# A change to a kernel

A Trainium2 kernel in raw Bass. Each change is traced through the code before it is run; then its result is given, and at the end why.

## The inputs

From the reference program:

~~~python
kernel_name = 'mk_adaln_d1_jaxref_r4_db5dc2'
_drawn_inputs = setup_inputs
def setup_inputs(seed: int=0):
    np.random.seed(seed)
    _w = jnp.asarray
    def _L0_attn_setup():
        import jax, jax.numpy as jnp
        import numpy as np
        NEG_INF = -1e+30
        key = jax.random.key(seed)
        k1, k2, k3 = jax.random.split(key, 3)
        B, S, D, H = (4, 512, 256, 16)
        dk = D // H
        x = jax.random.normal(k1, (B, S, D), dtype=jnp.float32)
        bound = 1.0 / np.sqrt(D)
        W_qkv = jax.random.uniform(k2, (3, H, dk, D), dtype=jnp.float32, minval=-bound, maxval=bound)
        W_o = jax.random.uniform(k3, (D, H * dk), dtype=jnp.float32, minval=-bound, maxval=bound)
        return {'x': x, 'W_qkv': W_qkv, 'W_o': W_o}
    _L0_attn_in = _L0_attn_setup()
    def _L0_ffn_setup():
        import jax, jax.numpy as jnp
        import numpy as np
        N_EMBD = 256
        EXPERT_SIZES = [(4, 256), (4, 512)]
        TOP_K = 2
        B, S = (1, 512)
        WIDTHS = []
        for count, size in EXPERT_SIZES:
            WIDTHS += [size] * count
        OFFSETS = np.concatenate([[0], np.cumsum(WIDTHS)]).astype(np.int64)
        E = len(WIDTHS)
        TOTAL_W = int(OFFSETS[-1])
        MAX_W = max(WIDTHS)
        def _stack_experts(w1, w2):
            W1e, W2e = ([], [])
            for e in range(E):
                off, wd = (int(OFFSETS[e]), WIDTHS[e])
                pad = MAX_W - wd
                W1e.append(jnp.pad(w1[:, off:off + wd], ((0, 0), (0, pad))))
                W2e.append(jnp.pad(w2[off:off + wd, :], ((0, pad), (0, 0))))
            return (jnp.stack(W1e), jnp.stack(W2e))
        key = jax.random.key(seed)
        k1, k2, k3, k4 = jax.random.split(key, 4)
        x = jax.random.normal(k1, (B, S, N_EMBD), jnp.float32)
        router_w = jax.random.normal(k2, (E, N_EMBD), jnp.float32) * 0.02
        w1 = jax.random.truncated_normal(k3, -3.0, 3.0, (N_EMBD, TOTAL_W), jnp.float32) * 0.02
        w2 = jax.random.truncated_normal(k4, -3.0, 3.0, (TOTAL_W, N_EMBD), jnp.float32) * 0.02
        return {'x': x, 'router_w': router_w, 'w1': w1, 'w2': w2}
    _L0_ffn_in = _L0_ffn_setup()
    _L0_c = _w((lambda *s: np.random.randn(*s).astype(np.float32) * 0.05)(4, 256))
    _L0_wmod = _w((lambda *s: np.random.randn(*s).astype(np.float32) * 0.05)(256, 6 * 256) * 256 ** (-0.5))
    _d = {'L0_attn_x': _L0_attn_in['x'], 'L0_attn_W_qkv': _L0_attn_in['W_qkv'], 'L0_attn_W_o': _L0_attn_in['W_o'], 'L0_ffn_router_w': _L0_ffn_in['router_w'], 'L0_ffn_w1': _L0_ffn_in['w1'], 'L0_ffn_w2': _L0_ffn_in['w2'], 'L0_c': _L0_c, 'L0_wmod': _L0_wmod}
    _x0 = _d['L0_attn_x']
    _d['L0_attn_x'] = jax.random.normal(jax.random.fold_in(jax.random.key(seed), 1), (4, 2048, 256), dtype=_x0.dtype)
    del _x0
    return _d
def setup_inputs(seed=0):
    import zlib
    import numpy as np
    out = dict(_drawn_inputs(seed))
    spreads = {}
    factors = {'L0_attn_W_qkv': 8.0,
     'L0_attn_W_o': 8.0,
     'L0_ffn_router_w': 7.796,
     'L0_ffn_w1': 7.461,
     'L0_ffn_w2': 6.823,
     'L0_c': 5.581,
     'L0_wmod': 5.455}
    for name, (base, spread) in spreads.items():
        noise = np.random.default_rng([zlib.crc32(name.encode()), seed]).standard_normal(out[name].shape)
        drawn = base * np.exp(spread * noise) if base else spread * noise
        out[name] = jnp.asarray(drawn.astype(out[name].dtype))
    for name, factor in factors.items():
        out[name] = (out[name] * factor).astype(out[name].dtype)
    return out
~~~

## The kernel

This version passes the check below. Parts that the changes do not touch are left out, as marked.

~~~python
from contextlib import ExitStack
from dataclasses import dataclass
from typing import Any
import concourse.bass as bass
from concourse import mybir
F32 = mybir.dt.float32
F32R = mybir.dt.float32r
BF16 = mybir.dt.bfloat16
I32 = mybir.dt.int32
ALU = mybir.AluOpType
ACT = mybir.ActivationFunctionType
AX = mybir.AxisListType
P = 128
B, S, D, H = 4, 2048, 256, 16
DK = D // H
T = B * S
KK = D // P
TB = 512
TT = TB // P
NBLK = T // TB
BPB = S // TB
# ... lines 22 to 24 left out
HG = 4
NG = B * H // HG
QT = S // P
PARTS = 3
STACK = 6 * DK
VW = 2 * DK
WIDTHS = [256] * 4 + [512] * 4
E = len(WIDTHS)
# ... lines 33 to 36 left out
UNITS = [(j, kt, max(0, kt - TT * j) * P) for j in range(BPB) for kt in range(TT * (j + 1))]
NU = len(UNITS)
# ... lines 39 to 63 left out
TURN = NU - 4
def chunk_plan():
    steps = [(n, k) for n in range(NU) for k in range(POINTS)]
# ... lines 67 to 70 left out
    span, total = sum(main_cost[n] for n, _ in early + late), sum(chunk_cost)
    ahead, share = 0, 0
    while share * span < total * sum(main_cost[n] for n, _ in late):
        share += chunk_cost[ahead]
        ahead += 1
    plan = [[] for _ in range(POINTS * NU)]
    for part, order in ((early, range(ahead, NC)), (late, range(ahead))):
        c, done, spent = order.start, 0, 0
        part_span, part_total = sum(main_cost[n] for n, _ in part), sum(chunk_cost[c] for c in order)
# ... lines 80 to 84 left out
                c += 1
        assert c == order.stop
    return ahead, plan
# ... lines 88 to 99 stand in the diff
    for g in range(NG):
# ... lines 101 to 118 stand in the diff
        def _(sp):
            for s in counts[0::4]:
                sp.sem_inc(s, FIRST)
# ... lines 122 to 139 left out
def adaln_layer(nc, x, wqkv_t, wo_t, rw_t, w1, w2, c_t, wmod, out):
    q_parts = nc.dram_tensor("q_parts", (D, PARTS, T), BF16, kind="Internal").ap()
    k_parts = nc.dram_tensor("k_parts", (D, PARTS, T), BF16, kind="Internal").ap()
    v_ones = nc.dram_tensor("v_ones", (T, H * VW), F32, kind="Internal").ap()
    contexts = nc.dram_tensor("contexts", (H * VW, T), F32, kind="Internal").ap()
    dens = nc.dram_tensor("dens", (NBLK, H, TB), F32, kind="Internal").ap()
    inverses = nc.dram_tensor("inverses", (NBLK, H, TB), F32, kind="Internal").ap()
    rows_out = nc.dram_tensor("rows_out", (E * CAP + TB, ROW), F32, kind="Internal").ap()
    acc = nc.dram_tensor("acc", (T + TB, D), F32, kind="Internal").ap()
    with ExitStack() as whole:
        def sb(name, shape, dt=F32, at=whole):
            return at.enter_context(nc.sbuf_tensor(name, shape, dt))
# ... lines 152 to 159 left out
        def bank(n, count=1):
# ... lines 161 to 169 left out
        keep = Keep(before=sb("before", [P, P]), ones=sb("ones_b", [P, P]), lower=sb("lower", [P, E, E]),
                    upto=sb("upto", [P, E, E]), token=sb("token", [P, T // P], I32), first_i=sb("first_i", [P, E], I32),
                    first=sb("first", [P, E]), used=sb("used", [P, E]), mod_rows=sb("mod_rows", [P, B, 2, D]),
                    gate_inv=sb("gate_inv", [P, B, D]), masks=sem("masks"))
# ... lines 174 to 178 left out
        attend(nc, sb, sem, bank, x, q_parts, k_parts, v_ones, contexts, dens, inverses, rows_out, acc,
# ... lines 180 to 184 left out
def block1(nc, sb_, sem, sems, counts, bank, x, wqkv_t, wo_t, rw_t, c_t, wmod, q_parts, k_parts, v_ones,
           wo_s, rw_s, ident, mod_t, gates, w_in):
    with ExitStack() as own:
        def sb(name, shape, dt=F32):
            return sb_(name, shape, dt, own)
# ... lines 190 to 218 left out
        rooted, inverted = sems("rooted"), sems("inverted")
# ... lines 220 to 225 left out
        with nc.Block() as block:
            @block.sync
            def _(sp):
# ... lines 229 to 246 left out
                for p in range(2):
                    sp.wait_ge(stored[p], FIRST + 16 * 5 * NBLK // 2)
# ... lines 249 to 267 left out
            def _(act):
# ... lines 269 to 276 left out
                nc.scalar.activation(wqkv_hi[:, :, :], wqkv_s[:, :, :], ACT.Copy).then_inc(wqkv_split, 1)
                act.wait_ge(ones_set, 2)
                def part_1(p, i, o):
# ... lines 280 to 282 left out
                    nc.scalar.activation(parts[p][:, o, 0, :], bank(2 + o), ACT.Copy).then_inc(part1[p], 1)
                def part_2(p, i, o):
                    act.wait_ge(rest1[p], FIRST + 4 * i + o + 1)
                    nc.scalar.activation(parts[p][:, o, 1, :], rest[:, o, :], ACT.Copy).then_inc(part2[p], 1)
                def values(p, i, half):
                    act.wait_ge(v_mm[p], FIRST + 2 * i + half + 1)
                    nc.scalar.activation(
                        vt[p][:, 2 * half:2 * half + 2, :, 0:DK],
                        bank(6 + half).rearrange("p (t h c) -> p t h c", t=2, h=H), ACT.Copy).then_inc(v_done[p], 1)
                def high_parts(p, i):
                    for k in range(KK):
                        act.wait_ge(ht_done[p], FIRST + KK * i + k + 1)
                        nc.scalar.activation(ht_hi[p][:, k, :], ht[p][:, k, :], ACT.Copy).then_inc(ht_high[p], 1)
# ... lines 296 to 325 left out
            def _(dve):
# ... lines 327 to 329 left out
                nc.vector.reciprocal(ce[:, :, :], ce[:, :, :]).then_inc(c_steps, 1)
# ... lines 331 to 365 left out
                def normalise(p, i):
                    dve.wait_ge(rooted[p], FIRST + i + 1)
                    nc.vector.reciprocal(rstd[p][:, :], rstd[p][:, :]).then_inc(inverted[p], 1)
                    dve.wait_ge(inverted[p], FIRST + i + 1)
# ... lines 370 to 500 left out
class Choice:
    def __init__(self, sb, name, places=1):
        self.gate_e = sb(f"gate_e_{name}", [P, TT, E])
# ... lines 504 to 547 left out
    def count(self, nc, tile, keep):
# ... lines 549 to 573 left out
def attend(nc, sb_, sem, bank, x, q_parts, k_parts, v_ones, contexts, dens, inverses, rows_out, acc,
           wo_s, rw_s, ident, mod_t, gates, w_in, keep, arena, w1, w2, w1_raw, w2_raw, raw_in, tiles):
    with ExitStack() as own:
        def sb(name, shape, dt=F32):
            return sb_(name, shape, dt, own)
        heads = arena[0:STACK + PARTS, :].bitcast(BF16)
        qs = heads[:, 0:HR * S].rearrange("p (r s) -> p r s", r=HR)
        qh = [qs[:, r, :] for r in range(HR)]
        kh = [heads[:, (HR + r) * S:(HR + r + 1) * S] for r in range(HR)]
        vs = [sb(f"vs{p}", [P, QT, HG, VW]) for p in range(2)]
        probs = [sb(f"probs{k}", [P, HG, TB]) for k in range(PB)]
# ... lines 585 to 588 left out
        maxima = [sb(f"maxima{p}", [P, HG, QT]) for p in range(2)]
        early = sb("early", [P, HG, QT, (S - 1) // CW])
        early_max = sb("early_max", [P, HG, QT])
        neg = [sb(f"neg{p}", [HG * QT, PARTS, P], BF16) for p in range(2)]
        neg_rest = sb("neg_rest", [HG * QT, P])
# ... lines 594 to 600 stand in the diff
        stats = sb("stats_b", [P, TT, 6])
        mv = sb("mv_b", [P, TT, 2])
        rstd = sb("rstd_b", [P, TT])
        choice = Choice(sb, "a")
# ... lines 605 to 617 left out
        heads_in = [sem(f"heads_in{r}") for r in range(HR)]
        v_in = [sem(f"v_in{p}") for p in range(2)]
        max_mm, max_done, max_all, max_t = sem("max_mm"), sem("max_done"), sem("max_all"), sem("max_t")
        neg_done, neg_in = sem("neg_done"), sem("neg_in")
        s_mm, exp_done, pv_mm, ctx_done = sem("s_mm"), sem("exp_done"), sem("pv_mm"), sem("ctx_done")
        ctx_stored = [sem(f"ctx_stored{k}") for k in range(2)]
        mod_mm, mod_steps = sem("modb_mm"), sem("modb_steps")
        sums_in, inverted, inverse_out = sem("sums_in"), sem("sums_inverted"), sem("inverse_out")
# ... lines 626 to 630 left out
        r_steps, count_mm, placed, used_done = sem("r_steps"), sem("count_mm"), sem("placed"), sem("used_done")
        over_done, over_out, sent = sem("over_done"), sem("over_out"), sem("sent")
        raw_zero, table_steps = sem("raw_zero"), sem("table_steps")
# ... lines 634 to 640 stand in the diff
        def slot_bank(kind, g, k):
            return bank(4 + SLOT[kind, g, k] % MS)
        with nc.Block() as block:
            def fetch(engine, n, done):
                cols = slice(n * TB, (n + 1) * TB)
                if n:
                    engine.wait_ge(h2_done, TT * n)
                    engine.wait_ge(over_out, 16 * n)
                else:
                    engine.wait_ge(mod_steps, 2 + B)
                for k in range(KK):
                    heads = slice(k * H // KK, (k + 1) * H // KK)
                    engine.dma_start(num[:, k, :], contexts[heads.start * VW:heads.stop * VW, cols].rearrange(
                        "(h c) t -> h c t", c=VW)[:, 0:DK, :]).then_inc(done, 16)
                    engine.dma_start(den[:, k, :], inverses[n][heads, :].unsqueeze(1).to_broadcast(
                        [H // KK, DK, TB])).then_inc(done, 16)
                engine.dma_start(xres[:, :, :], x[cols, :].rearrange("(t p) d -> p t d", p=P)
                                    ).then_inc(done, 16)
            @block.sync
            def _(sp):
                def load(a):
                    g, h = divmod(a, HG)
                    b, hg = divmod(g, NG // B)
                    if a >= HR:
                        sp.wait_ge(s_mm, NS * ((a - HR) // HG + 1))
                    rows = slice((hg * HG + h) * DK, (hg * HG + h + 1) * DK)
                    toks = slice(b * S, (b + 1) * S)
                    for side, src, same in ((qh[a % HR], q_parts, False), (kh[a % HR], k_parts, True)):
                        for r0, n, other in ((0, 3, 0), (3 * DK, 2, 1), (5 * DK, 1, 2)):
# ... lines 670 to 673 left out
                            sp.dma_start(side[r0:r0 + n * DK, :], s).then_inc(heads_in[a % HR], 16)
                def load_v(g):
                    b, hg = divmod(g, NG // B)
                    if g >= 2:
                        sp.wait_ge(pv_mm, NU * (g - 1))
                    src = v_ones[b * S:(b + 1) * S, hg * (HG * VW):(hg + 1) * (HG * VW)]
                    sp.dma_start(vs[g % 2][:, :, :, :].rearrange("p t h c -> p t (h c)"),
                                 src.rearrange("(t p) c -> p t c", p=P)).then_inc(v_in[g % 2], 16)
                def store(g, j):
                    b, hg = divmod(g, NG // B)
                    sp.wait_ge(ctx_done, BPB * g + j + 1)
                    sp.dma_start(contexts[hg * P:(hg + 1) * P, b * S + j * TB:b * S + (j + 1) * TB],
                                 ctx_out[j % 2][:, :]).then_inc(ctx_stored[j % 2], 16)
                    sp.dma_start(dens[b * BPB + j, hg * HG:(hg + 1) * HG, :],
# ... lines 688 to 709 stand in the diff
                    sp.wait_ge(s_mm, NS * NG)
                    sp.wait_ge(raw_zero, 2)
                    for k in range(KK):
# ... lines 713 to 719 left out
                for a in range(HG):
                    load(a)
                load_v(0)
                for a in range(HG, HR):
# ... lines 724 to 726 left out
                for g in range(NG):
                    for a in range(HG * g + HR - HG, HG * (g + 1) + HR - HG):
                        if HR <= a < HG * NG:
                            load(a)
                    if g:
# ... lines 732 to 739 stand in the diff
                            late_inverses(NBLK - BPB + j)
                            fetch(sp, NBLK - BPB + j, late_ctx_in)
                    if g + 1 < NG:
                        put_neg(g + 1)
                store(NG - 1, BPB - 1)
                late_inverses(NBLK - 1)
                fetch(sp, NBLK - 1, late_ctx_in)
                load_weights()
                for k in range(2):
                    sp.wait_ge(ctx_stored[k], 32 * NG * BPB // 2)
            @block.gpsimd
            def _(pool):
# ... lines 752 to 756 left out
                for r in range(HR):
                    pool.wait_ge(tables_set, 2 + r)
                    nc.gpsimd.memset(kh[r][STACK:STACK + PARTS, :], 1.0).then_inc(tables_set, 1)
                pool.wait_ge(tables_set, 2 + HR)
                nc.gpsimd.memset(row[:, :, :], 0.0).then_inc(tables_set, 1)
                nc.gpsimd.iota(empty_id[:, :], [[P, TT]], T, 1).then_inc(tables_set, 1)
                pool.wait_ge(tables_set, 4 + HR)
                nc.gpsimd.tensor_copy(row[:, :, D + E:D + E + 1].bitcast(I32), empty_id[:, :].unsqueeze(2)).then_inc(tables_set, 1)
                pool.wait_ge(tables_set, 5 + HR)
# ... lines 766 to 784 left out
                for i in range(FILLS):
                    if i >= 2:
                        pool.wait_ge(empty_out[i % 2], 16 * (i // 2) + 16 * TT * (1 - i % 2))
                    nc.gpsimd.dma_start(rows_out[i * TB:(i + 1) * TB, :].rearrange("(t p) c -> p t c", p=P),
# ... lines 789 to 805 stand in the diff
                                          keep.token[:, n * TT:(n + 1) * TT].unsqueeze(2)).then_inc(token_done, 1)
                def send(n):
# ... lines 808 to 810 left out
                    for t in range(TT):
                        for c in range(2):
                            nc.gpsimd.indirect_dma_start(
                                rows_out[:, :], bass.IndirectOffsetOnAxis(ap=choice.place[:, c, t:t + 1], axis=0),
                                row[:, t, :], None).then_inc(sent, 16)
                def store_over(n):
                    pool.wait_ge(over_done, n + 1)
# ... lines 818 to 825 stand in the diff
                    store_over(n)
                for n in LATE:
                    name_tokens(n)
                    store_over(n)
                    if n == NBLK - 1:
                        pool.wait_ge(s_mm, NS * NG)
# ... lines 832 to 834 left out
                pool.wait_ge(sent, 128 * NBLK)
                pool.wait_ge(over_out, 16 * NBLK)
            @block.scalar
            def _(act):
                def context(g, j):
                    act.wait_ge(pv_mm, NU * g + UNITS_TO[j])
                    if 2 * g + j // 2:
                        act.wait_ge(ctx_stored[j % 2], 32 * (2 * g + j // 2))
                    nc.scalar.activation(ctx_out[j % 2][:, :], bank(3), ACT.Copy).then_inc(ctx_done, 1)
                def root(n):
                    act.wait_ge(var_done, (2 * TT + 1) * (n + 1))
# ... lines 846 to 858 stand in the diff
                        if (u, h) == (u0 + 4, 2):
                            root(n)
                        for k in range(KK):
                            if (u, h) == (u0 + 6, 2 + k):
                                turned(n, k)
# ... lines 864 to 870 stand in the diff
                        for h in range(HG):
                            if h == 2 and u == LAG - 1 and g:
# ... lines 873 to 875 left out
                            at = HG * u + h
                            if g == NG - 1:
                                late(u, h)
                            elif n >= 0:
                                if at == SCORES_TO[DEVIATION] + 6:
                                    root(n)
                                for k in range(KK):
                                    if at == SCORES_TO[TRANSPOSE[k]] + 1:
                                        turned(n, k)
                                if at == SCORES_TO[ROUTE] + 1:
                                    router_exp(n)
                            s = NS * g + HG * u + h
# ... lines 888 to 890 left out
                context(NG - 1, BPB - 1)
                for u in range(NU, LATE[NBLK - 1] + 8):
                    for h in range(HG):
                        late(u, h)
            @block.vector
            def _(dve):
# ... lines 897 to 901 left out
                def chunk(g, c):
# ... lines 903 to 907 left out
                    tile = slot_bank("chunk", g, c)[:, 0:w]
# ... lines 909 to 915 left out
                def turn(g):
# ... lines 917 to 920 left out
                    dve.wait_ge(max_all, 2 * g + 1)
                    nc.vector.tensor_tensor(maxima[p][:, :, :], maxima[p][:, :, :], early_max[:, :, :], ALU.max
# ... lines 923 to 929 stand in the diff
                    nc.vector.scalar_tensor_tensor(out=neg_rest[:, :], in0=m, scalar=-1.0, in1=neg[p][:, 0, :],
                                                   op0=ALU.mult, op1=ALU.subtract).then_inc(neg_done, 1)
                    dve.wait_ge(neg_done, 4 * g + 2)
                    nc.vector.tensor_copy(neg[p][:, 1, :], neg_rest[:, :]).then_inc(neg_done, 1)
                    dve.wait_ge(neg_done, 4 * g + 3)
                    nc.vector.tensor_tensor(neg[p][:, 2, :], neg_rest[:, :], neg[p][:, 1, :], ALU.subtract
                                            ).then_inc(neg_done, 1)
                def widen():
                    for w in range(2):
                        nc.vector.tensor_copy(work[w][:, :].rearrange("p (k n) -> p k n", n=P),
                                              mod_t[:, 2 + w, :, :].rearrange("p k b -> p (k b)").unsqueeze(2).to_broadcast(
                                                  [P, KK * B, P])).then_inc(mod_steps, 1)
                def mod_row(b):
                    dve.wait_ge(mod_mm, b + 1)
                    nc.vector.tensor_copy(keep.mod_rows[:, b, :, :], slot_bank("mod", 1, b).rearrange(
                        "p (w d) -> p w d", w=2)).then_inc(mod_steps, 1)
                def gate_inverse(b):
                    nc.vector.reciprocal(keep.gate_inv[:, b, :], gates[:, b, D:2 * D]).then_inc(mod_steps, 1)
                def first_places():
                    dve.wait_ge(keep.masks, 10)
# ... lines 950 to 961 stand in the diff
                    else:
                        dve.wait_ge(late_ctx_in, 16 * (2 * KK + 1) * (n - EARLY_BLOCKS + 1))
                    nc.vector.tensor_tensor(num[:, :, :], num[:, :, :], den[:, :, :], ALU.mult).then_inc(ctx_norm, 1)
                def gate_attention(n, half):
                    dve.wait_ge(o_mm, 2 * n + half + 1)
# ... lines 967 to 973 stand in the diff
                    dve.wait_ge(gated_done, 2 * n + half + 1)
                    ts = slice(2 * half, 2 * half + 2)
# ... lines 976 to 996 left out
                def modulate(n):
                    dve.wait_ge(rooted, n + 1)
                    nc.vector.reciprocal(rstd[:, :], rstd[:, :]).then_inc(rstd_done, 1)
# ... lines 1000 to 1007 left out
                def over_gate(n):
                    if n == 0:
                        dve.wait_ge(mod_steps, 2 + 2 * B)
# ... lines 1011 to 1015 left out
                def count(n):
                    dve.wait_ge(count_mm, n + 1)
# ... lines 1018 to 1024 stand in the diff
                        gate_attention(n, half)
                    for half in range(2):
                        residual(n, half)
                    statistics(n)
                    deviation(n)
# ... lines 1030 to 1037 stand in the diff
                    choice.share(nc, dve, n, RS, r_steps, row)
                    count(n)
                def entry(step, ins):
# ... lines 1041 to 1047 stand in the diff
                                widen()
                            if c in MOD:
                                mod_row(MOD.index(c))
                            if c in GATE_INVERSE:
                                gate_inverse(GATE_INVERSE.index(c))
# ... lines 1053 to 1060 stand in the diff
                                gate_attention(n, PROJECT.index(c))
                            if c in RESIDUAL:
                                residual(n, RESIDUAL.index(c))
                            if c == STATISTICS:
                                statistics(n)
                            if c == DEVIATION:
                                deviation(n)
                            if c == CENTRE:
                                centre(n)
                            if c == MODULATE:
                                modulate(n)
                            if c == PROBABILITY:
                                dve.wait_ge(r_exp, n + 1)
                                choice.compare(nc, dve, n, RS, r_steps, keep)
                            if c == RANK:
                                choice.order(nc, dve, n, RS, r_steps, keep)
                            if c == SHARE:
                                choice.share(nc, dve, n, RS, r_steps, row)
                            if c == COUNT:
                                count(n)
                            if c == OVER:
# ... lines 1082 to 1088 stand in the diff
                entry(1, nc.vector.tensor_tensor(need[:, :], keep.used[:, :], keep.first[:, :], ALU.subtract))
                entry(2, nc.vector.tensor_scalar(need[:, :], need[:, :], float(TB - 1), None, ALU.add))
                entry(3, nc.vector.tensor_copy(need_i[:, :], need[:, :]))
# ... lines 1092 to 1110 left out
            def _(pe):
                pe.wait_ge(tables_set, 2 + HR)
                pe.wait_ge(mask_set, 3)
                pe.wait_ge(w_in, 32)
                def take(kind, g, k):
                    slot = SLOT[kind, g, k]
                    if slot >= MS:
                        pe.wait_ge(*freed(slot - MS))
                    return bank(4 + slot % MS)
                def max_chunk(g, c):
                    h, t, k0, w, _ = CHUNKS[c]
                    a = HG * g + h
                    if c == 0 or CHUNKS[c - 1][0] != h:
                        pe.wait_ge(heads_in[a % HR], 96 * (a // HR + 1))
                    tile = take("chunk", g, c)
                    nc.tensor.matmul(tile[:, 0:w], qh[a % HR][0:STACK, t * P:(t + 1) * P],
                                     kh[a % HR][0:STACK, k0:k0 + w], start=True, stop=True).then_inc(max_mm, 1)
                def max_turn(g):
                    pe.wait_ge(max_all, 2 * (g + 1))
                    nc.tensor.transpose(take("turn", g, 0)[0:HG * QT, 0:P],
                                        maxima[g % 2][:, :, :].rearrange("p h t -> p (h t)"), ident[:, :]
                                        ).then_inc(max_t, 1)
                def mod_rows(b):
                    tile = take("mod", 1, b)
                    pe.wait_ge(mod_steps, 2)
                    for w in range(2):
                        for k in range(KK):
                            mm = nc.tensor.matmul(tile[:, w * D + k * P:w * D + (k + 1) * P],
                                                  work[w][:, (k * B + b) * P:(k * B + b + 1) * P], ident[:, :],
# ... lines 1140 to 1146 stand in the diff
                            mm = nc.tensor.matmul(tile[:, t * D:(t + 1) * D],
                                                  num[:, k, (2 * half + t) * P:(2 * half + t + 1) * P], wo_s[:, k, :],
# ... lines 1149 to 1161 stand in the diff
                            mm = nc.tensor.matmul(tile[:, t * E:(t + 1) * E], h2t[:, k, t * P:(t + 1) * P],
# ... lines 1163 to 1174 stand in the diff
                        if c in PROJECT:
                            project(n, PROJECT.index(c))
                        if c in TRANSPOSE:
                            transposes(n, TRANSPOSE.index(c))
                        if c == ROUTE:
                            route(n)
                        if c == COUNT:
                            count(n)
                    max_chunk(g, c)
                def late(u, k):
                    for n, u0 in LATE.items():
                        for half in range(2):
                            if (u, k) == (u0 + 1, 1 + 2 * half):
                                project(n, half)
                        for half in range(KK):
                            if (u, k) == (u0 + 6, 1 + half):
                                transposes(n, half)
                        if (u, k) == (u0 + 7, 1):
                            route(n)
                        if (u, k) == (u0 + 9, 1):
                            count(n)
                def score(g, u, h):
# ... lines 1197 to 1203 stand in the diff
                                          qh[a % HR][:, j * TB + q0:(j + 1) * TB], start=True, stop=not DIAG[u])
                    if DIAG[u]:
# ... lines 1206 to 1208 left out
                def p_v(g, u):
# ... lines 1210 to 1214 left out
                    pe.wait_ge(exp_done, NS * g + HG * (u + 1))
                    for h in range(HG):
# ... lines 1217 to 1220 left out
                def step(g):
                    def chunks(n):
                        if g == NG - 1:
                            late(*divmod(n, POINTS))
                            return
                        for c in PLAN[n]:
                            if n < POINTS * TURN:
                                stream(g + 1, c)
                            elif g + 2 < NG:
# ... lines 1230 to 1258 left out
def experts(nc, sb_, sem, bank, rows_out, acc, ident, w1_raw, w2_raw, raw_in, tiles):
    with ExitStack() as own:
        def sb(name, shape, dt=F32):
            return sb_(name, shape, dt, own)
# ... lines 1263 to 1283 left out
        with nc.Block() as block:
# ... lines 1285 to 1331 left out
            def _(act):
# ... lines 1333 to 1349 left out
                def high_rows(i):
                    p = i % 2
                    for k in range(KK):
# ... lines 1353 to 1355 left out
                        nc.scalar.activation(h_hi[p][:, k, :], bank(6 + k), ACT.Copy).then_inc(g_hi, 1)
                def weigh(i):
# ... lines 1358 to 1362 left out
                    for t in range(TT):
                        nc.scalar.activation(y[p][:, t, :], bank(2 + 2 * p + t // 2)[:, (t % 2) * D:(t % 2 + 1) * D],
                                             ACT.Copy, scale=share[i % 3][:, t:t + 1]).then_inc(y_done, 1)
# ... lines 1366 to 1370 left out
                def high_hidden(q):
# ... lines 1372 to 1374 left out
                    nc.scalar.activation(hid_hi[q % HB][:, :], hid[q % HB][:, :], ACT.Copy).then_inc(hi_done, 1)
# ... lines 1376 to 1510 left out
def gate_out(nc, sb_, sem, acc, gates, out):
    with ExitStack() as own:
# ... lines 1513 to 1516 left out
        with nc.Block() as block:
# ... lines 1518 to 1535 left out
            def _(sp):
                for n in range(NBLK):
                    load(sp, n)
                sp.wait_ge(out_done, 16 * NBLK)
# ... lines 1540 to 1577 left out
~~~

## The check

Each version is built for the chip and then run in the instruction-level simulator with its race detector on. The run must end, and the outputs must be finite and agree with the reference within bounds. A version can fail by a data race, a semaphore race, a deadlock, NaN or inf, wrong values, a read of memory that it has not written, or a refusal by the build. The simulator fills memory that was never written with NaN and refuses most reads of bytes that still belong to an earlier tile.

## Change 1, to the kernel above

~~~diff
--- before.py
+++ after.py
@@ -88,12 +88,12 @@
 AHEAD, PLAN = chunk_plan()
 HR = 9
 FILLS = (E * CAP + TB) // TB
-LATE = {NBLK - 5: 2, NBLK - 4: 12, NBLK - 3: 21, NBLK - 2: 31, NBLK - 1: NU + 1}
+LATE = {NBLK - 4: 10, NBLK - 3: 20, NBLK - 2: 30, NBLK - 1: NU + 1}
 EARLY_BLOCKS = NBLK - len(LATE)
 WIDEN, MOD, GATE_INVERSE, FIRST_PLACES = 20, (30, 34, 38, 42), (60, 80, 100, 120), 140
-INVERT, CONTEXT, PROJECT, RESIDUAL, STATISTICS, DEVIATION = 32, 50, (56, 60), (66, 70), 75, 79
-CENTRE, MODULATE, TRANSPOSE, ROUTE, PROBABILITY, RANK = 84, 90, (97, 101), 110, 120, 123
-SHARE, COUNT, OVER = 126, 136, 146
+INVERT, CONTEXT, PROJECT, RESIDUAL, STATISTICS, DEVIATION = 36, 54, (60, 64), (70, 74), 79, 83
+CENTRE, MODULATE, TRANSPOSE, ROUTE, PROBABILITY, RANK = 88, 94, (101, 105), 113, 123, 126
+SHARE, COUNT, OVER = 129, 138, 148
 SCORES_TO = {c: HG * (n // POINTS) + (1, 2, 2, 3, 4)[n % POINTS] for n, cs in enumerate(PLAN) for c in cs}
 def psum_stream():
     uses = []
@@ -101,18 +101,20 @@
         for c in range(NC):
             if g == 1 and c in MOD:
                 uses.append(("mod", g, MOD.index(c)))
-            if g > BPB:
+            if g >= BPB:
                 for kind, at in (("project", PROJECT), ("transpose", TRANSPOSE), ("route", (ROUTE,)), ("count", (COUNT,))):
                     if c in at:
                         uses.append((kind, g, at.index(c)))
             uses.append(("chunk", g, c))
         uses.append(("turn", g, 0))
     for n in LATE:
-        uses += [(kind, n + BPB + 1, k) for kind, k in (("project", 0), ("project", 1), ("transpose", 0),
+        uses += [(kind, n + BPB, k) for kind, k in (("project", 0), ("project", 1), ("transpose", 0),
                                                          ("transpose", 1), ("route", 0), ("count", 0))]
     return uses
 STREAM = psum_stream()
 SLOT = {use: n for n, use in enumerate(STREAM)}
+def neg_stores(g):
+    return sum(PARTS if HG * m % HR <= HR - HG else 2 * PARTS for m in range(g + 1))
 def count_from_first(nc, counts):
     with nc.Block() as block:
         @block.sync
@@ -594,7 +596,7 @@
         ctx_out = [sb(f"ctx_out{k}", [P, TB]) for k in range(2)]
         empty_id = sb("empty_id", [P, TT], I32)
         work = [sb(f"work{k}", [P, KK * TB]) for k in range(4)]
-        sums = sb("sums", [P, BPB * H * TB // P])
+        sums = sb("sums", [P, H * TB // P])
         num, den, h2t = (w[:, :].rearrange("p (k t) -> p k t", k=KK) for w in work[0:3])
         centred, over, gated, xres = (w[:, :].rearrange("p (t d) -> p t d", t=TT) for w in work)
         row = sb("row", [P, TT, ROW])
@@ -634,7 +636,7 @@
         late_sums_in, late_inverse_out, late_ctx_in = sem("late_sums_in"), sem("late_inverse_out"), sem("late_ctx_in")
         def freed(slot):
             kind, g, k = STREAM[slot]
-            n = g - BPB - 1
+            n = g - BPB
             return {"chunk": (max_done, NC * g + k + 1), "turn": (neg_done, 4 * g + 2), "mod": (mod_steps, 2 + k + 1),
                     "project": (gated_done, 2 * n + k + 1), "transpose": (h2t_done, KK * n + k + 1),
                     "route": (r_exp, n + 1), "count": (used_done, n + 3)}[kind]
@@ -688,22 +690,23 @@
                                  ctx_out[j % 2][DK:P:VW, :]).then_inc(ctx_stored[j % 2], 16)
                 def put_neg(g):
                     sp.wait_ge(neg_done, 4 * (g + 1))
-                    for h in range(HG):
+                    first = HG * g % HR
+                    run = min(HG, HR - first)
+                    for h0, r0, heads in ((0, first, run), (run, 0, HG - run))[0:1 if run == HG else 2]:
                         for n in range(PARTS):
-                            sp.dma_start(qh[(HG * g + h) % HR][STACK + n:STACK + n + 1, :].rearrange(
-                                "a (t c) -> a t c", c=P), neg[g % 2][h * QT:(h + 1) * QT, n, :]).then_inc(neg_in, 16)
+                            sp.dma_start(qs[STACK + n:STACK + n + 1, r0:r0 + heads, :].rearrange("a h (t c) -> a (h t) c", c=P),
+                                         neg[g % 2][h0 * QT:(h0 + heads) * QT, n, :]).then_inc(neg_in, 16)
                 def late_inverses(n):
-                    i = n - (NBLK - BPB)
-                    for k in range(2):
-                        sp.wait_ge(ctx_stored[k], 32 * (2 * (NG - 1) + (n % BPB + 2 - k) // 2))
+                    i, j = n - EARLY_BLOCKS, n % BPB
+                    sp.wait_ge(ctx_stored[j % 2], 32 * (2 * (NG - 1) + j // 2 + 1))
                     if i:
                         sp.wait_ge(late_inverse_out, 16 * i)
                     else:
-                        sp.wait_ge(inverse_out, 16 * (B - 1))
-                    sp.dma_start(sums[:, 0:H * TB // P], dens[n].rearrange("h (c t) -> (h c) t", t=H * TB // P)
+                        sp.wait_ge(inverse_out, 16 * n)
+                    sp.dma_start(sums[:, :], dens[n].rearrange("h (c t) -> (h c) t", t=H * TB // P)
                                  ).then_inc(late_sums_in, 16)
-                    sp.wait_ge(inverted, B - 1 + i + 1)
-                    sp.dma_start(inverses[n].rearrange("h (c t) -> (h c) t", t=H * TB // P), sums[:, 0:H * TB // P]
+                    sp.wait_ge(inverted, n + 1)
+                    sp.dma_start(inverses[n].rearrange("h (c t) -> (h c) t", t=H * TB // P), sums[:, :]
                                  ).then_inc(late_inverse_out, 16)
                     sp.wait_ge(late_inverse_out, 16 * (i + 1))
                 def load_weights():
@@ -732,8 +735,6 @@
                         store(g - 1, BPB - 1)
                         if g + 1 < NG:
                             load_v(g + 1)
-                    if g + 1 == NG:
-                        fetch(sp, NBLK - BPB - 1, late_ctx_in)
                     for j in range(BPB - 1):
                         store(g, j)
                         if g + 1 == NG:
@@ -789,17 +790,17 @@
                                         row[:, :, :]).then_inc(empty_out[i % 2], 16)
                 for k in range(2):
                     pool.wait_ge(empty_out[k], 16 * ((FILLS + 1 - k) // 2) + 16 * TT * (1 - k))
-                def inverses_of(b):
-                    for k in range(2):
-                        pool.wait_ge(ctx_stored[k], 64 * (NG // B) * (b + 1))
-                    if b:
-                        pool.wait_ge(inverse_out, 16 * b)
-                    nc.gpsimd.dma_start(sums[:, :], dens[b * BPB:(b + 1) * BPB].rearrange(
-                        "n h (c t) -> (n h c) t", t=BPB * H * TB // P)).then_inc(sums_in, 16)
-                    pool.wait_ge(inverted, b + 1)
-                    nc.gpsimd.dma_start(inverses[b * BPB:(b + 1) * BPB].rearrange(
-                        "n h (c t) -> (n h c) t", t=BPB * H * TB // P), sums[:, :]).then_inc(inverse_out, 16)
-                    pool.wait_ge(inverse_out, 16 * (b + 1))
+                def inverses_of(n):
+                    g, j = BPB * (n // BPB + 1) - 1, n % BPB
+                    pool.wait_ge(ctx_stored[j % 2], 32 * (2 * g + j // 2 + 1))
+                    if n:
+                        pool.wait_ge(inverse_out, 16 * n)
+                    nc.gpsimd.dma_start(sums[:, :], dens[n].rearrange("h (c t) -> (h c) t", t=H * TB // P)
+                                        ).then_inc(sums_in, 16)
+                    pool.wait_ge(inverted, n + 1)
+                    nc.gpsimd.dma_start(inverses[n].rearrange("h (c t) -> (h c) t", t=H * TB // P), sums[:, :]
+                                        ).then_inc(inverse_out, 16)
+                    pool.wait_ge(inverse_out, 16 * (n + 1))
                 def name_tokens(n):
                     pool.wait_ge(sent, 128 * n)
                     nc.gpsimd.tensor_copy(row[:, :, D + E:D + E + 1].bitcast(I32),
@@ -818,8 +819,7 @@
                     nc.gpsimd.dma_start(acc[n * TB:(n + 1) * TB, :].rearrange("(t p) d -> p t d", p=P),
                                         over[:, :, :]).then_inc(over_out, 16)
                 for n in range(EARLY_BLOCKS):
-                    if n % BPB == 0:
-                        inverses_of(n // BPB)
+                    inverses_of(n)
                     fetch(pool, n, ctx_in)
                     name_tokens(n)
                     send(n)
@@ -846,13 +846,13 @@
                     nc.scalar.activation(rstd[:, :], rstd[:, :], ACT.Sqrt).then_inc(rooted, 1)
                 def turned(n, k):
                     act.wait_ge(t_mm, KK * n + k + 1)
-                    nc.scalar.activation(h2t[:, k, :], slot_bank("transpose", n + BPB + 1, k), ACT.Copy
+                    nc.scalar.activation(h2t[:, k, :], slot_bank("transpose", n + BPB, k), ACT.Copy
                                          ).then_inc(h2t_done, 1)
                 def router_exp(n):
                     act.wait_ge(r_mm, n + 1)
                     if n:
                         act.wait_ge(r_steps, RS * n)
-                    nc.scalar.activation(choice.gate_e[:, :, :], slot_bank("route", n + BPB + 1, 0)[:, 0:TT * E].rearrange(
+                    nc.scalar.activation(choice.gate_e[:, :, :], slot_bank("route", n + BPB, 0)[:, 0:TT * E].rearrange(
                         "p (t e) -> p t e", e=E), ACT.Exp, scale=-1.0).then_inc(r_exp, 1)
                 def late(u, h):
                     for n, u0 in LATE.items():
@@ -864,7 +864,7 @@
                         if (u, h) == (u0 + 7, 2):
                             router_exp(n)
                 for g in range(NG):
-                    n = g - BPB
+                    n = g - BPB + 1
                     for u, (j, kt, q0) in enumerate(UNITS):
                         if NU * g + u >= PB:
                             act.wait_ge(pv_mm, NU * g + u - PB + 1)
@@ -923,7 +923,7 @@
                                             ).then_inc(max_all, 1)
                     dve.wait_ge(max_t, g + 1)
                     if g >= 2:
-                        dve.wait_ge(neg_in, 16 * HG * PARTS * (g - 1))
+                        dve.wait_ge(neg_in, 16 * neg_stores(g - 2))
                     m = slot_bank("turn", g, 0)[0:HG * QT, 0:P]
                     nc.vector.tensor_scalar(neg[p][:, 0, :], m, -1.0, None, ALU.mult).then_inc(neg_done, 1)
                     dve.wait_ge(neg_done, 4 * g + 1)
@@ -950,12 +950,12 @@
                     nc.vector.tensor_copy(keep.first[:, :], keep.first_i[:, :]).then_inc(used_done, 1)
                     dve.wait_ge(used_done, 1)
                     nc.vector.tensor_copy(keep.used[:, :], keep.first[:, :]).then_inc(used_done, 1)
-                def invert(b):
-                    dve.wait_ge(sums_in, 16 * (b + 1))
+                def invert(n):
+                    if n < EARLY_BLOCKS:
+                        dve.wait_ge(sums_in, 16 * (n + 1))
+                    else:
+                        dve.wait_ge(late_sums_in, 16 * (n - EARLY_BLOCKS + 1))
                     nc.vector.reciprocal(sums[:, :], sums[:, :]).then_inc(inverted, 1)
-                def late_invert(n):
-                    dve.wait_ge(late_sums_in, 16 * (n - (NBLK - BPB) + 1))
-                    nc.vector.reciprocal(sums[:, 0:H * TB // P], sums[:, 0:H * TB // P]).then_inc(inverted, 1)
                 def normalise_contexts(n):
                     if n < EARLY_BLOCKS:
                         dve.wait_ge(ctx_in, 16 * (2 * KK + 1) * (n + 1))
@@ -967,7 +967,7 @@
                     if n:
                         dve.wait_ge(r_mm, n)
                     nc.vector.tensor_tensor(gated[:, 2 * half:2 * half + 2, :],
-                                            slot_bank("project", n + BPB + 1, half).rearrange("p (t d) -> p t d", d=D),
+                                            slot_bank("project", n + BPB, half).rearrange("p (t d) -> p t d", d=D),
                                             gates[:, n // BPB, 0:D].unsqueeze(1).to_broadcast([P, 2, D]),
                                             ALU.mult).then_inc(gated_done, 1)
                 def residual(n, half):
@@ -1018,7 +1018,7 @@
                     if n:
                         dve.wait_ge(sent, 128 * n)
                     choice.put(nc, dve, n, RS, r_steps, used_done, n + 3, placed,
-                               slot_bank("count", n + BPB + 1, 0), keep)
+                               slot_bank("count", n + BPB, 0), keep)
                 def late(n):
                     normalise_contexts(n)
                     for half in range(2):
@@ -1030,8 +1030,8 @@
                     centre(n)
                     modulate(n)
                     over_gate(n)
-                    if n + 1 < NBLK:
-                        late_invert(n + 1)
+                    if n + 2 < NBLK:
+                        invert(n + 1)
                     dve.wait_ge(r_exp, n + 1)
                     choice.compare(nc, dve, n, RS, r_steps, keep)
                     choice.order(nc, dve, n, RS, r_steps, keep)
@@ -1041,7 +1041,7 @@
                     ins.then_inc(table_steps, 1)
                     dve.wait_ge(table_steps, step + 1)
                 for g in range(NG):
-                    n = g - BPB - 1
+                    n = g - BPB
                     for c in range(NC):
                         if g == 1:
                             if c == WIDEN:
@@ -1053,8 +1053,8 @@
                             if c == FIRST_PLACES:
                                 first_places()
                         if n >= 0:
-                            if c == INVERT and n % BPB == 0:
-                                invert(n // BPB)
+                            if c == INVERT:
+                                invert(n)
                             if c == CONTEXT:
                                 normalise_contexts(n)
                             if c in PROJECT:
@@ -1082,7 +1082,10 @@
                                 over_gate(n)
                         chunk(g, c)
                     turn(g)
+                invert(EARLY_BLOCKS)
                 for n in LATE:
+                    if n == NBLK - 1:
+                        invert(n)
                     late(n)
                 entry(0, nc.vector.tensor_copy(tile_f[:, :], tile_i[:, :]))
                 dve.wait_ge(used_done, NBLK + 2)
@@ -1140,7 +1143,7 @@
                                                   start=True, stop=True)
                     mm.then_inc(mod_mm, 1)
                 def project(n, half):
-                    tile = take("project", n + BPB + 1, half)
+                    tile = take("project", n + BPB, half)
                     pe.wait_ge(ctx_norm, n + 1)
                     for t in range(2):
                         for k in range(KK):
@@ -1149,13 +1152,13 @@
                                                   start=(k == 0), stop=(k == KK - 1))
                     mm.then_inc(o_mm, 1)
                 def transposes(n, k):
-                    tile = take("transpose", n + BPB + 1, k)
+                    tile = take("transpose", n + BPB, k)
                     pe.wait_ge(h2_done, TT * (n + 1))
                     for t in range(TT):
                         mm = nc.tensor.transpose(tile[:, t * P:(t + 1) * P], row[:, t, k * P:(k + 1) * P], ident[:, :])
                     mm.then_inc(t_mm, 1)
                 def route(n):
-                    tile = take("route", n + BPB + 1, 0)
+                    tile = take("route", n + BPB, 0)
                     pe.wait_ge(h2t_done, KK * (n + 1))
                     for t in range(TT):
                         for k in range(KK):
@@ -1163,12 +1166,12 @@
                                                   rw_s[:, k, :], start=(k == 0), stop=(k == KK - 1))
                     mm.then_inc(r_mm, 1)
                 def count(n):
-                    tile = take("count", n + BPB + 1, 0)
+                    tile = take("count", n + BPB, 0)
                     pe.wait_ge(r_steps, RS * n + 8)
                     pe.wait_ge(keep.masks, 10)
                     choice.count(nc, tile, keep).then_inc(count_mm, 1)
                 def stream(g, c):
-                    n = g - BPB - 1
+                    n = g - BPB
                     if g == 1 and c in MOD:
                         mod_rows(MOD.index(c))
                     if n >= 0:
@@ -1197,7 +1200,7 @@
                     j, kt, q0 = UNITS[u]
                     a, s = HG * g + h, NS * g + HG * u + h
                     if u == 0 and h == 0:
-                        pe.wait_ge(neg_in, 16 * HG * PARTS * (g + 1))
+                        pe.wait_ge(neg_in, 16 * neg_stores(g))
                     if s >= SB:
                         pe.wait_ge(exp_done, s - SB + 1)
                     mm = nc.tensor.matmul(bank(s % SB)[:, q0:TB], kh[a % HR][:, kt * P:(kt + 1) * P],
~~~

### Trace

**1. The hunks in order.**
- Constants: `LATE` has four blocks (12 to 15, start units 10, 20, 30, 41), so `EARLY_BLOCKS` = 12. The per-block chunk markers move later by 2 to 4.
- `psum_stream`: blocks enter at `g >= BPB`, key `n + BPB`. `neg_stores` is new.
- `sums` shrinks from 256 to 64 columns.
- `freed`: `n = g - BPB`.
- `put_neg`: DMAs over several heads on `qs`, semaphore `neg_in`. `late_inverses`: new waits.
- SP's `fetch` of block 11 is removed.
- Pool: `inverses_of` runs per block, for every early block.
- ACT: `slot_bank` keys, and `n = g - BPB + 1`.
- DVE: the `neg_in` wait, one `invert`, `slot_bank` keys, `n = g - BPB`, `invert` calls in and around `late`.
- PE: `take` keys, `n = g - BPB`, the `neg_in` wait in `score`.

**2. Are the block indices consistent across engines?**
B=4, NBLK=16, BPB=4, NG=16, NU=4+8+12+16=40.
DVE and PE: streams g=4..15 give n=0..11. ACT runs stream g+1 beside group g: g=3 gives n=0, and g=14 gives n=11. Group 15 takes `late`. Every early block appears once on each engine.
PSUM keys: early n+4 = 4..15, late 16..19, no clash. `freed` inverts the key with `g - BPB`. For n=0, `freed` gives `gated_done` 1 for the slot of `project` half 0, and `gate_attention(0, 0)` makes it 1. The `mod` entry does not use n. All users of `slot_bank` and `take` for project, transpose, route and count carry the new key.
The late slot order (project, project, transpose, transpose, route, count) must match PE's. Count falls at u0+9 and the next project at u0+11: 19 then 21, 29 then 31, 39 then 42. It matches.

**3. `put_neg`.**
g=0: first=0, run=4, one segment, three DMAs. g=2: first=8, run=1, segments (0,8,1) and (1,0,3): head 8 goes to ring place 8, heads 9..11 to places 0..2, source partitions 0:16 and 16:64. g=4: first=7, run=2, places 7,8 then 0,1. All match `(HG*g+h) % HR`.
Destination `"a h (t c) -> a (h t) c"`: the head stride is S=2048 elements and the t stride 128; 16*128=2048, so (h t) merges into one step. Partition dim 0 has one row; later dims step along that row. The source takes its partitions in dim 0 with unit step. This respects the Trainium skill's rule (SBUF page) that partitions come from dim 0 alone. The dtype is bf16 on both sides, so SP needs no cast.
Shapes [1,64,128] against [64,128] differ only by the leading 1, as the replaced [1,16,128] against [16,128] did.

**4. `neg_in` counts.**
`neg_stores` adds 3 when 4m%9 <= 5, else 6. The code uses one segment exactly when 9-first >= 4, the same condition. Cumulative: 3, 6, 12, 15, 21.
PE waits `16 * neg_stores(g)`, the sum through g. DVE waits `neg_stores(g - 2)`, the set that last read `neg[g%2]`.
Could another set's increments satisfy the wait? `put_neg(g+1)` waits `neg_done` 4(g+2), which needs `max_turn(g+1)`. By the printed TURN split that is late in PE's step g, after `score(g,0,0)` has passed its wait. So set g has landed before set g+1 starts, and the counts are unambiguous.

**5. Inversion per early block.**
n=0: group 3, j=0, wait `ctx_stored[0]` >= 32*(6+0+1)=224. Each group puts two stores of 32 on each parity semaphore; through (3,0) that is seven, 224. n=3: group 3, j=3, 32*8=256 on parity 1. n=11: group 11, j=3, 32*24=768.
Could a later store fill the count, as the skill's DMA page warns for a shared semaphore? (3,2) reuses `ctx_out[0]`; ACT's `context` first waits `ctx_stored[j % 2]` >= 32*7, and the store waits `ctx_done`. So (3,2) cannot start until (3,0) has landed. The same chain covers groups 0..2, and `fetch` reads only the same columns.
`sums` is [128,64]; `dens[n]` as (16*8) x 64 is 128 x 64. It is overwritten after `inverse_out` 16n, read back after `inverted` n+1, and DVE waits `sums_in` 16(n+1). Each arrow is present.

**6. Can DVE's earlier `invert(0)` deadlock?**
Stream 4 now runs mostly in step 3, the step that produces (3,0). DVE blocks before chunk 36 until `context(3,0)` is stored. PE can go on while banks are free: `bank(4 + slot % MS)` over eight banks gives at most four, so PE stops at chunk 40. Before that point it must have issued `p_v(3, 0..3)`, which comes at unit 3+LAG.
Cost of head 0's forty chunks is a quarter of the total (assuming 512-wide chunks); the share taken ahead by the three units past `TURN` is roughly 5 percent. The remainder up to chunk 40 is about 21 percent of the early span, which puts chunk 40 near unit 6 to 7. With LAG of two, p_v of unit 3 is at unit 5. LAG and the costs are left out, so the margin is only estimated.
SP does not stand in the way: loads in g=3 wait `s_mm` 3*NS, already met, and `store(3,0)` precedes `put_neg(4)`. n=4 and n=8 repeat this; the other blocks' contexts come from an earlier step.

**7. Shifted markers.**
DEVIATION to MODULATE stays 11 chunks apart, ROUTE to PROBABILITY 10. ACT's `root` needs six scores past chunk 83; the narrow chunks after it still spread over about three units. RANK and SHARE (126, 129) precede COUNT (138) as before. No two markers coincide.

**8. Late inversions.**
`late_inverses(12)`: `ctx_stored[0]` 32*31, `inverse_out` 192 (twelve pool inversions), `inverted` 13. Parity values are 31, 31, 32, 32 stores for j=0..3. SP issues the wait right after its own store, so no later store can contribute.
DVE calls: `invert(12)` before the loop; late(12) calls 13, late(13) calls 14, late(14) has 16 < 16 false; block 15 is inverted at its own start. Each once.
`fetch` on SP now starts at 12: `late_ctx_in` 80*(n-12+1), first 80. The removed fetch of 11 moved to pool, where `ctx_in` reaches 80*12.

**9. Late deadlock?**
invert(13) stands before compare(12), which PE's count(12) at unit 19 needs. It needs (15,1): p_v through unit 11, at 11+LAG, before 19. invert(14): p_v through 23, before PE's count(13) at 29. invert(15) would need the whole step while count(14) sits at unit 39 inside it; the `n + 2 < NBLK` test keeps it out, and `if n == NBLK - 1` places it after late(14). Project(12) at 11, (13) at 21, (14) at 31 follow their contexts (4, 12, 24 units plus the lag). Block 15 at unit 42 follows the step. ACT's tail range ends at 48, which includes router_exp at u0+7.

**10. Weighing.**
No count disagrees and no read lacks its writer. The riskiest access is `inverses_of(0)` reading `dens` while step 3 still runs; `pool.wait_ge(ctx_stored[j % 2], 32 * (2 * g + j // 2 + 1))` closes it, with `context`'s own wait. The remaining doubt is the unseen LAG and chunk plan in step 6, where a failure would be a deadlock. The forecast is that it passes.

Verdict before the run: it passes the check (chance of passing: 84 in 100).

### Result

The version passed the check. It also gave the right result on a Trainium2 chip.

## Why change 1 passed

A near version deadlocked:

~~~text
DeadlockException: Deadlock detected!
simulate(): machine quiescent with 19 timeline(s) still parked — deadlock:
  core 0 I-18734: parked on SemWait { wait: SyncWait { sync_type: semaphore, id: 204, ant_name: Some("late_sums_in"), wait_mode: sem_ge_imm, wait_value: Some(64), wait_reg: None }, receive_overhead_ns: 7 }
  core 0 I-2365: parked on SemWait { wait: SyncWait { sync_type: semaphore, id: 172, ant_name: Some("ctx_done"), wait_mode: sem_ge_imm, wait_value: Some(64), wait_reg: None }, receive_overhead_ns: 0 }
[cut]
~~~

From that version to this one:

~~~diff
--- before.py
+++ after.py
@@ -1031,5 +1031,5 @@
                     modulate(n)
                     over_gate(n)
-                    if n + 1 < NBLK:
+                    if n + 2 < NBLK:
                         invert(n + 1)
                     dve.wait_ge(r_exp, n + 1)
@@ -1085,4 +1085,6 @@
                 invert(EARLY_BLOCKS)
                 for n in LATE:
+                    if n == NBLK - 1:
+                        invert(n)
                     late(n)
                 entry(0, nc.vector.tensor_copy(tile_f[:, :], tile_i[:, :]))
~~~

The easiest place to break is the inversion of block 15. `LATE` now starts block 14 at unit 30, so PE's `count(14)`, at `(u0 + 9, 1)`, falls at unit 39, inside group 15's step, since `NU` is 40. That count waits `r_steps`, which DVE raises in `late(14)` only after the optional `invert(n + 1)`.

The near version called `invert(15)` there. It waits `late_sums_in` for 16*(15-12+1) = 64, the value that I-18734 is parked on. SP loads those sums only after `store(NG - 1, BPB - 1)`, which waits `ctx_done` for 4*15+3+1 = 64, the value of I-2365. ACT's last `context` waits for all of the step's `p_v`, which PE reaches only past `count(14)`. The message names no instruction's source, but in the printed code no other wait has either semaphore at that value.

Here `if n + 2 < NBLK` keeps `invert(15)` out of `late(14)`, and `if n == NBLK - 1` places it after. Before the change, block 14 started at 31, so its count fell at unit 40, past the step. The rule, that an engine runs its queue in order, comes from the code and a skill page; the cycle is put together from the code, and the message shows two of its waits.

The trace in hindsight. Step 9 decided it, naming the very cycle: `invert(15)` against `count(14)` at unit 39. The cause is right, though step 10 ranked `inverses_of(0)` as riskiest.

Step 7: "No two markers coincide" is false: `GATE_INVERSE` and `PROJECT` both hold 60. It is harmless, as the first acts at `g == 1` and the second at g of 4 or more. Step 2: "the next project at u0+11" fails for the last pair, 30+11 = 41; it is at 42, as that step's own list says.

Step 6 rested on a guessed LAG, chunk widths and costs, step 7's unit spread was estimated, and step 4 relied on the unseen body of PE's step. The pass settles the deadlock doubt of step 6 for this version.

To carry over. When a software pipeline's start units move, check each in-order engine for a wait placed before work that another engine needs inside the same step, and whether that wait's producer comes only at the step's end.
